# A change to a kernel

A Trainium2 kernel in Tile. Each change is traced through the code before it is run; then its result is given, and at the end why.

## The inputs

The reference program's inputs, by name, type and shape:

~~~text
x: float32 [4, 512, 512]
ctx_2048: float32 [4, 64, 512]
itok_Sx4_0_63: int32 [512, 4]
g_xattn: float32 [2]
g_ffn: float32 [2]
L0_xattn_desc_router: float32 [64, 512]
L0_xattn_W_q: float32 [512, 512]
L0_xattn_b_q: float32 [512]
L0_ffn_gate_w: float32 [32, 512]
L0_ffn_bias: float32 [32]
L0_ffn_w_gate: float32 [32, 256, 512]
L0_ffn_w_up: float32 [32, 256, 512]
L0_ffn_w_down: float32 [32, 512, 256]
L0_ffn_sg: float32 [256, 512]
L0_ffn_su: float32 [256, 512]
L0_ffn_sd: float32 [512, 256]
L1_ffn_router_w: float32 [8, 512]
L1_ffn_gate_w: float32 [8, 512, 352]
L1_ffn_up_w: float32 [8, 512, 352]
L1_ffn_down_w: float32 [8, 352, 512]
L1_ffn_s_gate_w: float32 [512, 704]
L1_ffn_s_gate_b: float32 [704]
L1_ffn_s_up_w: float32 [512, 704]
L1_ffn_s_up_b: float32 [704]
L1_ffn_s_down_w: float32 [704, 512]
L1_ffn_s_down_b: float32 [512]
~~~

## The kernel

This version passes the check below. Parts that the changes do not touch are left out, as marked.

~~~python
import math
from contextlib import ExitStack
import concourse.bass as bass
import concourse.tile as tile
from concourse import mybir
from concourse._compat import with_exitstack
from concourse.masks import make_identity
F32 = mybir.dt.float32
I32 = mybir.dt.int32
AF = mybir.ActivationFunctionType
ALU = mybir.AluOpType
AX = mybir.AxisListType
PSUM = bass.MemoryType.PSUM
DRAM = bass.MemoryType.DRAM
P = 128
B, S, D = 4, 512, 512
T = B * S
NT = T // P
TB = S // P
DC = D // P
N = 64
KSET = 4
HEADS = 16
HD = D // HEADS
E0, K0, I0, CAP = 32, 6, 256, 192
SCALE0 = 1.5
LIMIT0 = 10.0
HC = CAP - P
NT2 = 3 * E0 // 2
NSLOT = E0 * CAP
E1, I1 = 8, 352
# ... lines 32 to 37 stand in the diff
NW = 3
WROW = 2 * DC * I1
IS = [2 * P + P // 2, 3 * P]
GROUPS = [[TB * b + g for b in range(B)] for g in range(TB)]
EARLY = 2
PLACE = {t: (g, j) for g, ts in enumerate(GROUPS) for j, t in enumerate(ts)}
# ... lines 44 to 52 left out
def flamingo_gated(
    ctx: ExitStack,
    tc: tile.TileContext,
    x, xT, ctxs, kblk, vblk, itok, g_xattn, g_ffn,
    descT, w_q, b_q,
    gate0T, bias0, wgu0, wd0, wsgu0, wsd0,
    gate1T, wgu1, wd1, wsgu1a, wsgu1b, wsd1, sgb1, sub1, sdb1,
    out,
):
    nc = tc.nc
    V, A, G, PE = nc.vector, nc.scalar, nc.gpsimd, nc.tensor
    const = ctx.enter_context(tc.tile_pool(name="const", bufs=1))
    dram = ctx.enter_context(tc.tile_pool(name="dram", bufs=1, space=DRAM))
    sm = ctx.enter_context(tc.tile_pool(name="sm", bufs=2))
    work = ctx.enter_context(tc.tile_pool(name="work", bufs=2))
    ps_t = ctx.enter_context(tc.tile_pool(name="ps_t", bufs=2, space=PSUM))
    ps = ctx.enter_context(tc.tile_pool(name="ps", bufs=2, space=PSUM))
    h_dram = dram.tile([T, D + E0], F32, name="h_dram")
    y_dram = dram.tile([NSLOT + P, D], F32, name="y_dram")
    cnt_dram = dram.tile([(NT + 1) * E0, P], F32, name="cnt_dram")
    h4_dram = dram.tile([T, D], F32, name="h4_dram")
    slot_dram = dram.tile([E1 * T, 2], F32, name="slot_dram")
    y4_dram = dram.tile([2 * T, D], F32, name="y4_dram")
    xs = [const.tile([P, D], F32, name=f"x{t}") for t in range(NT)]
# ... lines 77 to 84 left out
    itok_sb = const.tile([P, TB, KSET], I32, name="itok_sb")
# ... lines 86 to 108 left out
    A.activation(gx, gx, AF.Tanh)
    A.activation(gf, gf, AF.Tanh)
    ident = const.tile([P, P], F32, name="ident")
    make_identity(nc, ident)
    ones = const.tile([P, P], F32, name="ones")
    V.memset(ones, 1.0)
    tri = const.tile([P, P], F32, name="tri")
    G.affine_select(
        out=tri, in_=ones, compare_op=ALU.is_gt, fill=0.0, base=0,
# ... lines 118 to 121 left out
    tokid = const.tile([P, NT], I32, name="tokid")
    G.iota(tokid, pattern=[[P, NT]], base=0, channel_multiplier=1)
# ... lines 124 to 132 left out
    G.iota(iota_i, pattern=[[1, N]], base=0, channel_multiplier=0)
# ... lines 134 to 147 left out
    G.iota(expert_i, pattern=[[2, NQ], [0, 3]], base=0, channel_multiplier=0)
# ... lines 149 to 154 left out
    G.iota(zrow_i, pattern=[[-3 * P, NQ], [-2 * P, 2]], base=NSLOT, channel_multiplier=1)
# ... lines 156 to 178 left out
    def exp_parts(e, c, m, q):
        magic = 12582912.0
# ... lines 181 to 208 left out
    before = ExitStack()
    ENG = mybir.EngineType
    before.enter_context(tc.manual_schedule(engines={ENG.PE, ENG.DVE, ENG.Activation}))
# ... lines 212 to 248 left out
    A.activation(mrow, pm, AF.Identity, accum_out=msum)
# ... lines 250 to 267 left out
    PARTS = [[0], [1], [2, 3]]
# ... lines 269 to 291 left out
    def pick1(u):
        na = len(PARTS[u])
        n = B * na
        a = sm12.tile([P, 5, n], F32, name=f"a1_{u}", tag="a1", bufs=2)
# ... lines 296 to 301 left out
        p, a0 = divmod(PARTS[u][0], 2)
# ... lines 303 to 322 left out
    def mix1(u):
# ... lines 324 to 333 left out
        def sums(kk, a):
# ... lines 335 to 362 left out
    def norm2(p):
        nm, ss, va, nb, _ = [norms2[p][:, j, :] for j in range(5)]
# ... lines 365 to 376 left out
    def logits2(p):
# ... lines 378 to 385 left out
        A.copy(lT[: 2 * E0, :], pl[: 2 * E0, :])
# ... lines 387 to 389 left out
        lgs[p] = sm12.tile([P, NP * E0], F32, name=f"lg{p}", tag="lg", bufs=2)
        A.copy(lgs[p], plt.rearrange("p k e -> p (k e)"))
# ... lines 392 to 395 left out
    sel2 = sm12.tile([P, B, TB, E0], F32, name="sel2")
    rows2 = sm12.tile([P, B, TB, E0], F32, name="rows2")
    G.memset(rows2[:, :, 0, :], 0.0)
    def gate2(p):
        lg, (w, u, z, c, m, q, _) = lgs[p], [chain[:, j, :] for j in range(7)]
        V.scalar_tensor_tensor(c, lg, -1.0, lg, ALU.mult, ALU.min)
        exp_parts(u, c, m, q)
        yield
# ... lines 404 to 411 left out
        V.scalar_tensor_tensor(w, lg, 0.0, w, ALU.max, ALU.add)
        yield
# ... lines 414 to 419 left out
        yield
# ... lines 421 to 424 left out
        V.tensor_scalar(
            sel, mr.rearrange("p (k a) e -> p k a e", a=2)[:, :, :, :E0], HIT, None, ALU.is_equal
# ... lines 427 to 432 left out
        yield
# ... lines 434 to 443 left out
        hd = h_dram.rearrange("(k j p) d -> p k j d", j=TB, p=P)
        for a in range(2):
            nc.sync.dma_start(out=hd[:, :, 2 * p + a, D:], in_=wts[:, :, a, :])
    def load_w0(w, wgu_d, wd_d):
        wgu = wbuf[w % NW][:, : 2 * DC * I0].rearrange("p (c i) -> p c i", c=DC)
        wd = wbuf[w % NW][:, 2 * DC * I0 :][:, : I0 // P * D].rearrange("p (c d) -> p c d", d=D)
        nc.sync.dma_start(out=wgu, in_=wgu_d)
        nc.sync.dma_start(out=wd, in_=wd_d)
        return wgu, wd
# ... lines 453 to 457 left out
    def shared0(g, wgu, wd, early):
        it = work.tile([P, I0 // P, S], F32, name=f"it0s_{g}", tag="it")
        for ic in range(I0 // P):
            pg = ps.tile([P, S], F32, name=f"pg0s_{g}_{ic}", tag="g")
            pu = ps.tile([P, S], F32, name=f"pu0s_{g}_{ic}", tag="u")
            for i0, p_ in ((0, pg), (I0, pu)):
                for c in range(DC):
                    PE.matmul(
# ... lines 466 to 471 stand in the diff
                A.mul(it[:, ic, :], pu, gf[:, 0:1])
                G.tensor_tensor(it[:, ic, :], it[:, ic, :], sg, ALU.mult)
                G.tensor_scalar(it[:, ic, :], it[:, ic, :], lim[:, 0:1], lim[:, 1:2], ALU.min, ALU.max)
            else:
                V.scalar_tensor_tensor(it[:, ic, :], sg, gf[:, 0:1], pu, ALU.mult, ALU.mult)
                V.tensor_scalar(it[:, ic, :], it[:, ic, :], lim[:, 0:1], lim[:, 1:2], ALU.min, ALU.max)
            yield
        for j, t in enumerate(GROUPS[g]):
            po = ps.tile([P, D], F32, name=f"po0s_{t}", tag="o")
            if early:
                PE.matmul(po, lhsT=ident, rhs=xs[t], start=True, stop=False)
            for ic in range(I0 // P):
                PE.matmul(
                    po, lhsT=it[:, ic, j * P : (j + 1) * P], rhs=wd[:, ic, :],
                    start=(ic == 0 and not early), stop=(ic == I0 // P - 1),
                )
            if early:
                A.copy(xs[t], po)
            else:
                V.tensor_tensor(xs[t], po, xs[t], ALU.add)
            yield
    def run(steps):
        for _ in steps:
            pass
    ws0 = load_w0(0, wsgu0, wsd0)
# ... lines 497 to 499 left out
    run(pick1(0))
    look1(1)
    next(mix[0])
    next(mix[0])
    score1(1)
    run(pick1(1))
    look1(2)
    next(mix[1])
    next(mix[1])
    pick = pick1(2)
    next(pick)
    norm2(0)
    turn2(0)
    run(pick)
    logits2(0)
    for _ in range(2):
        next(mix[2])
        next(mix[2])
    route0, route1 = gate2(0), gate2(1)
    early0, early1 = [shared0(g, *ws0, True) for g in range(EARLY)]
    next(early0)
    next(route0)
    norm2(1)
    next(early0)
    turn2(1)
    run(route0)
    logits2(1)
    run(early0)
    next(early1)
    next(early1)
    for _ in range(4):
        next(route1)
# ... lines 532 to 537 left out
    V.tensor_tensor(rows2, rows2, upto[:, :B, None, :].to_broadcast([P, B, TB, E0]), ALU.add)
    ptot = ps.tile([P, NT, E0], F32, name="ptot", tag="g")
    prior = rows2.rearrange("p k j e -> p (k j) e")
    PE.matmul(ptot[:, : NT - 1, :], lhsT=ones, rhs=prior[:, 1:, :], start=True, stop=True)
    PE.matmul(ptot[:, NT - 1, :], lhsT=ones, rhs=upto[:, B, :], start=True, stop=True)
    run(route1)
    pcnt = ps.tile([P, B, P], F32, name="pcnt", tag="u")
    for k in range(B):
        PE.matmul(pcnt[:, k, :], lhsT=sel2[:, k, :, :], rhs=tri1, start=True, stop=False)
        PE.matmul(pcnt[:, k, :], lhsT=rows2[:, k, :, :], rhs=ones, start=False, stop=True)
    counts = work.tile([P, B, P], F32, name="counts", tag="row", bufs=NROW)
    A.copy(counts, pcnt)
    nc.sync.dma_start(out=cnt_dram[: NT * E0, :].rearrange("(k p) t -> p k t", p=P), in_=counts)
    ppos = ps.tile([P, NT, E0], F32, name="ppos", tag="o")
    PE.matmul(ppos, lhsT=tri, rhs=sel2.rearrange("p k j e -> p (k j) e"), start=True, stop=False)
    PE.matmul(ppos, lhsT=ones, rhs=prior, start=False, stop=True)
    ended = flat[:, : NT * E0]
# ... lines 555 to 559 left out
    for r, h, s_, p_ in ((0, 0, 0, slice(0, P)), (2, 0, 1, slice(0, P)), (1, 1, 0, slice(0, HC)), (1, 1, 1, slice(HC, P))):
        V.scalar_tensor_tensor(
            lookf[p_, :, r], in_tile[p_, h, s_::2], float(E0), expert[p_, :, r], ALU.mult, ALU.add
        )
    look2 = const.tile([P, NT2], I32, name="look2")
    V.tensor_copy(look2, lookf.rearrange("p q r -> p (q r)"))
    tok2 = const.tile([P, NT2], F32, name="tok2")
    V.scalar_tensor_tensor(
        tok2, lookf.rearrange("p q r -> p (q r)"), float(P // E0), neg4e.rearrange("p q r -> p (q r)"),
# ... lines 569 to 571 left out
    get2 = const.tile([P, NT2], I32, name="get2")
    rows_of = const.tile([P, NT, 8], I32, name="rows_of")
# ... lines 574 to 576 left out
    back_, zrow_ = [
        v.rearrange("p q s -> p (q s)")[:, None, :].to_broadcast([P, NT, E0]) for v in (back, zrow)
    ]
    V.scalar_tensor_tensor(key2, ppos, float(P), back_, ALU.is_ge, ALU.mult)
    V.tensor_tensor(key2, key2, ppos, ALU.subtract)
    V.scalar_tensor_tensor(
        kept2, ppos, float(CAP), sel2.rearrange("p k j e -> p (k j) e"), ALU.is_lt, ALU.mult
# ... lines 584 to 586 left out
    run(early1)
    before.close()
    by_hand = ExitStack()
    by_hand.enter_context(tc.manual_schedule(engines={ENG.PE, ENG.DVE}))
    loop = ExitStack()
    loop.enter_context(tc.manual_schedule(engines={ENG.Pool, ENG.SP}))
    def views4(w):
        wgu = wbuf[w % NW][:, :WROW].rearrange("p (a c i) -> p a c i", a=2, c=DC)
        return wgu, wbuf[w % NW][:, WROW:].rearrange("p (c d) -> p c d", d=D)
    chunks = [(0, P), (P, P), (2 * P, I1 - 2 * P)]
# ... lines 597 to 609 stand in the diff
    def parts0(i):
        q, r = divmod(i, 3)
        if r == 1:
            return [(slice(0, HC), 2 * q), (slice(HC, P), 2 * q + 1)]
        return [(slice(0, P), 2 * q + r // 2)]
    def weights0(i):
        for _, e in parts0(i):
# ... lines 617 to 620 left out
    def find0(k):
        found[k] = work.tile([P, 4, P], F32, name=f"found{k}", tag="xn")
        for j, i in enumerate(FIND[k]):
            G.indirect_dma_start(
                out=found[k][:, j, :],
                out_offset=None,
                in_=cnt_dram[:, :],
                in_offset=bass.IndirectOffsetOnAxis(ap=look2[:, i : i + 1], axis=0),
                bounds_check=(NT + 1) * E0 - 1,
                oob_is_err=False,
            )
            yield
    def count0(k):
# ... lines 634 to 639 left out
        V.tensor_scalar(get2[:, c], tok, float(T - 1), None, ALU.min)
    def get0(i):
        rows0[i] = work.tile([P, D + E0], F32, name=f"xb{i}", tag="row", bufs=NROW)
        G.indirect_dma_start(
            out=rows0[i],
            out_offset=None,
            in_=h_dram[:, :],
            in_offset=bass.IndirectOffsetOnAxis(ap=get2[:, i : i + 1], axis=0),
            bounds_check=T - 1,
            oob_is_err=False,
# ... lines 650 to 653 left out
    def up0(i):
        xbT, xb = xbTs.pop(i), rows0.pop(i)
        gu = ps.tile([P, 2 * I0], F32, name=f"gu{i}", tag="g")
# ... lines 657 to 663 left out
        A.activation(sg[:, :I0], gu[:, :I0], AF.Silu)
# ... lines 665 to 669 left out
    def turn0(i):
        pt = ps.tile([P, I0 // P, P], F32, name=f"ptj{i}", tag="u")
# ... lines 672 to 675 left out
        A.copy(its[i], pt)
    def down0(i):
        it = its.pop(i)
        po = ps.tile([P, D], F32, name=f"pob{i}", tag="o")
# ... lines 680 to 688 left out
    def mean3(b):
        pmn = ps.tile([P, D], F32, name=f"pmn{b}", tag="o")
        h = slice(b % 2 * N, (b % 2 + 1) * N)
        PE.matmul(pmn, lhsT=inv_n[h, :], rhs=ctx_sb[h, b // 2, :], start=True, stop=True)
        for t in range(b * TB, (b + 1) * TB):
            n = N if t % TB == TB - 1 else P
# ... lines 695 to 697 left out
    for k in range(2):
        run(find0(k))
# ... lines 700 to 705 left out
    run(find0(2))
    k2 = sm12.tile([P, NT, 8], F32, name="k2")
    for t in range(NT):
        V.max(out=k2[:, t, :], in_=key2[:, t, :])
    V.tensor_scalar(rows_of, k2, -1.0, zrow[:, 0, 0:1], ALU.mult, ALU.add)
    some = [t for t in range(NT) if FETCH[t] < K0]
# ... lines 712 to 714 left out
    beyond = const.tile([P, 1], I32, name="beyond")
# ... lines 716 to 719 left out
    for i in range(NT2):
# ... lines 721 to 730 left out
        next(find, None)
# ... lines 732 to 734 left out
        elif i + 3 == NT2:
            ws0 = load_w0(1 + E0, wsgu0, wsd0)
        nc.sync.dma_start(out=y_dram[i * P : (i + 1) * P, :], in_=y)
        if i < B:
            mean3(i)
        if i == B:
            pov = ps.tile([P, len(some)], F32, name="pov", tag="o")
            PE.matmul(pov, lhsT=ones, rhs=over, start=True, stop=True)
            n_over = sm12.tile([P, 1], F32, name="n_over")
            V.tensor_reduce(n_over, pov, AX.X, ALU.add)
# ... lines 745 to 751 stand in the diff
    scope3 = ExitStack()
    between = scope3.enter_context(tc.tile_pool(name="between", bufs=1))
    TURN = [2, 0, 3, 1]
    FIRST = [2, 3, 0, 1]
    T2 = 2 * TB
    s4, mr4 = [[c4.tile([P, T2, E1 + 6], F32, name=f"{n}_{i}") for i in range(2)] for n in ("s4", "mr4")]
    v84, rep4 = [[c4.tile([P, T2, 8], F32, name=f"{n}_{i}") for i in range(2)] for n in ("v84", "rep4")]
    sel4 = [c4.tile([P, T2, E1], F32, name=f"sel4_{i}") for i in range(2)]
# ... lines 760 to 762 left out
    prior4 = c4.tile([P, NT + 1, E1], F32, name="prior4")
    G.memset(prior4[:, 0, :], 0.0)
    base_i = c4.tile([P, E1], I32, name="base_i")
    G.iota(base_i, pattern=[[-T, E1]], base=E1 * T, channel_multiplier=0)
    base4 = c4.tile([P, E1], F32, name="base4")
    G.tensor_copy(base4, base_i)
    ent = c4.tile([P, NT, 2, 2], F32, name="ent")
    ent_i = c4.tile([P, NT, 2], I32, name="ent_i")
    for i in range(2):
        for k in range(2):
            g, g2 = TURN[2 * i : 2 * i + 2]
            G.iota(
                ent_i[:, i * T2 : (i + 1) * T2, k].rearrange("p (g j) -> p g j", g=2),
                pattern=[[(g2 - g) * P, 2], [TB * P, TB]], base=1 + k * T + g * P, channel_multiplier=1,
            )
    G.tensor_copy(ent[:, :, :, 0], ent_i)
    cmask = c4.tile([P, N], F32, name="cmask")
    for h in range(2):
        G.affine_select(
            out=cmask[h * N : (h + 1) * N, :], in_=ones[h * N : (h + 1) * N, :N], compare_op=ALU.is_ge,
            fill=0.0, base=0, pattern=[[-1, N]], channel_multiplier=1,
        )
    gate1p = c4.tile([P, DC, 32], F32, name="gate1p")
    G.memset(gate1p, 0.0)
    G.tensor_copy(gate1p[:, :, :E1], gate1_sb)
    fold = c4.tile([P, E1], F32, name="fold")
# ... lines 789 to 791 left out
    tile_i = c4.tile([P, NT4], I32, name="tile_i")
    G.iota(
        tile_i[:, :NTS].rearrange("p (k w) -> p k w", w=NW), pattern=[[1, NTS // NW], [NTS // NW, NW]],
        base=0, channel_multiplier=0,
    )
    G.iota(tile_i[:, NTS:], pattern=[[1, NT4 - NTS]], base=NTS, channel_multiplier=0)
    stats4 = [c4.tile([P, 3, TB], F32, name=f"st4_{g}") for g in range(B)]
    def look4(t):
# ... lines 800 to 802 left out
        A.activation(
            sq, xs[t], AF.Square, bias=stats4[g][:, 1, j : j + 1], accum_out=stats4[g][:, 2, j : j + 1]
        )
    def fetch(t, k):
        yk = between.tile([P, D], F32, name=f"yk{t}_{k}", tag="yk", bufs=NYK)
        G.indirect_dma_start(
            out=yk,
            out_offset=None,
            in_=y_dram[:, :],
            in_offset=bass.IndirectOffsetOnAxis(ap=rows_of[:, t, k : k + 1], axis=0),
            bounds_check=NSLOT + P - 1,
            oob_is_err=False,
        )
        return yk
    def sums4():
        todo = [(t, k) for g in FIRST for t in GROUPS[g] for k in range(FETCH[t])]
        coming = [fetch(*todo[n]) for n in range(NYK)]
        for n, (t, k) in enumerate(todo):
            g, j = PLACE[t]
            if k < FETCH[t] - 1:
                V.tensor_tensor(xs[t], xs[t], coming.pop(0), ALU.add)
            else:
                V.scalar_tensor_tensor(
                    xs[t], xs[t], 1.0, coming.pop(0), ALU.mult, ALU.add, accum_out=stats4[g][:, 0, j : j + 1]
                )
                look4(t)
            if n + NYK < len(todo):
                coming.append(fetch(*todo[n + NYK]))
            yield
    def scales4(g, tag):
        a = sm4.tile([P, 2, TB], F32, name=f"va4_{tag}", tag="va4", bufs=3)
        V.tensor_scalar(a[:, 0, :], stats4[g][:, 2, :], 1.0 / D, EPS, ALU.mult, ALU.add)
        rs = rsqrt(a[:, 0, :], TB, f"ln4_{tag}")
        V.tensor_tensor(a[:, 1, :], stats4[g][:, 1, :], rs, ALU.mult)
        return rs, a[:, 1, :]
    rows4n = {}
# ... lines 839 to 850 stand in the diff
            PE.matmul(pl[32 * c : 32 * c + 32, :], lhsT=gate1p[:, c, :], rhs=lnT[g][:, c, :], start=True, stop=True)
        lT = work.tile([P, S], F32, name=f"lT4_{g}", tag="xn")
        A.copy(lT, pl)
        yield
        pl = ps_t.tile([P, TB, E1], F32, name=f"plt4_{g}", tag="pt")
        for j in range(TB):
            PE.matmul(pl[:, j, :], lhsT=lT[:, j * P : (j + 1) * P], rhs=fold, start=True, stop=True)
        def take():
            i, h = divmod(TURN.index(g), 2)
            h = slice(h * TB, (h + 1) * TB)
            s, v8, rep, mr, sel = [v[i][:, h] for v in (s4, v84, rep4, mr4, sel4)]
            V.tensor_copy(s[:, :, :E1], pl)
            for j in range(TB):
                V.max(out=v8[:, j, :], in_=s[:, j, :E1])
            V.tensor_copy(rep[:, :, :2], v8[:, :, :2])
            for j in range(TB):
                V.match_replace(out=mr[:, j, :], in_to_replace=rep[:, j, :], in_values=s[:, j, :], imm_value=HIT)
            V.tensor_scalar(sel, mr[:, :, :E1], HIT, None, ALU.is_equal)
            n = TURN.index(g) * TB
            for j in range(TB):
                V.tensor_tensor(prior4[:, n + j + 1, :], prior4[:, n + j, :], sel[:, j, :], ALU.add)
        yield take
    def places4(i):
        pos = ps.tile([P, T2, E1], F32, name=f"pos4_{i}", tag="u")
# ... lines 875 to 881 stand in the diff
            key, pos, -1.0, base4[:, None, :].to_broadcast([P, T2, E1]), ALU.mult, ALU.add
        )
        V.tensor_tensor(key, key, sel, ALU.mult)
        k8 = sm4.tile([P, T2, 8], F32, name=f"k84_{i}", tag="k84", bufs=1)
        for j in range(T2):
# ... lines 887 to 921 stand in the diff
    nc.sync.dma_start(out=ub_sb, in_=sub1)
# ... lines 923 to 933 stand in the diff
        for t in some:
            for k in range(FETCH[t], K0):
                V.tensor_tensor(xs[t], xs[t], fetch(t, k), ALU.add)
    by_hand.enter_context(tc.manual_schedule(engines={ENG.PE, ENG.DVE}))
    cneg = c4.tile([P, N], F32, name="cneg")
    V.tensor_scalar(cneg, cmask, 1.0, 10000.0, ALU.subtract, ALU.mult)
    inv_sqrt_hd = 1.0 / math.sqrt(HD)
    queries = []
    def query3():
        rs, nb = scales4(B - 1, "q")
        for j, t in enumerate(GROUPS[B - 1]):
            q = work.tile([P, D], F32, name=f"q{t}", tag="row", bufs=NROW)
            A.activation(q, xs[t], AF.Identity, bias=nb[:, j : j + 1], scale=rs[:, j : j + 1])
            queries.append(q)
    def stage3(pair):
        bs = pairs3[pair]
        last = GROUPS[B - 1][2 * pair : 2 * pair + 2]
        qs = queries[2 * pair : 2 * pair + 2]
        qT2 = work.tile([P, 2, DC, N], F32, name=f"qT{pair}", tag="xnT", bufs=3)
        qTs = [qT2[:, j] for j in range(2)]
        for qT, q, t in zip(qTs, qs, last):
            transposed(qT, q, f"ptq{t}", part=slice(P - N, P))
        yield
        at_, aT_ = [lnT[1 + 2 * pair][:, c : c + 2, :] for c in (0, 2)]
# ... lines 958 to 964 stand in the diff
                for cc in range(2):
                    c = 2 * half + cc
                    PE.matmul(
                        pq[j * N : (j + 1) * N, 4 * cc : 4 * cc + 4, :],
                        lhsT=qTs[j][:, c, :], rhs=kbs[j][:, c, :, :], start=True, stop=True,
                    )
            pqs.append(pq)
        yield
# ... lines 973 to 978 left out
        mx = sm.tile([P, HEADS], F32, name=f"mx{pair}", tag="mx")
        V.tensor_reduce(mx, at, AX.X, ALU.max)
        V.tensor_tensor(at, at, mx[:, :, None].to_broadcast([P, HEADS, N]), ALU.subtract)
        A.activation(at, at, AF.Exp)
        yield
# ... lines 984 to 986 left out
        yield
        for half in range(2):
            pt = ps_t.tile([P, 4, P], F32, name=f"pta{pair}_{half}", tag="pt")
# ... lines 990 to 992 left out
            A.copy(aT[:, 4 * half : 4 * half + 4, :], pt)
        pas = []
        for j, b in enumerate(bs):
            pa = ps.tile([P, D], F32, name=f"pa{b}", tag="o")
            for r in range(HEADS // 2):
                PE.matmul(
                    pa[N:P, r * 2 * HD : (r + 1) * 2 * HD],
                    lhsT=aT[:, r, j * N : (j + 1) * N], rhs=vbs[j][:, r, :, :], start=True, stop=True,
                )
            pas.append(pa)
        yield
        for t, pa in zip(last, pas):
# ... lines 1005 to 1010 left out
        yield
    def shared4(u, w, g, wd2=None):
        wgu, wd = views_s4(u, w)
        it = work.tile([P, 3, S], F32, name=f"it1_{u}_{g}", tag="it")
        for ic in range(3):
            pg = ps.tile([P, S], F32, name=f"pg1_{u}_{g}_{ic}", tag="g")
            pu = ps.tile([P, S], F32, name=f"pu1_{u}_{g}_{ic}", tag="u")
            parts = [(slice(0, P), slice(0, S))]
            if u == 0 and ic == 2:
                parts = [(slice(h * N, (h + 1) * N), slice(h * S // 2, (h + 1) * S // 2)) for h in range(2)]
            n = S // len(parts)
            i = slice(ic * P, min(ic * P + P, IS[u]))
            for a, p_ in enumerate((pg, pu)):
                for c in range(DC):
                    for m, k in parts:
                        PE.matmul(
                            p_[m, :n], lhsT=wgu[:, a, c, i], rhs=lnT[g][:, c, k], start=(c == 0), stop=(c == DC - 1)
                        )
            yield
            sg = work.tile([P, S], F32, name=f"sg1_{u}_{g}_{ic}", tag="sg")
            A.activation(sg[:, :n], pg[:, :n], AF.Silu, bias=gb_sb[:, u, ic : ic + 1])
            V.scalar_tensor_tensor(
                it[:, ic, :n], pu[:, :n], ub_sb[:, u, ic : ic + 1], sg[:, :n], ALU.add, ALU.mult
            )
            yield
        for j in range(TB // 2):
            two = (j, j + TB // 2)
            pos = [ps.tile([P, D], F32, name=f"po1_{u}_{g}_{k}", tag="o") for k in two]
            for po, k in zip(pos, two):
                last = 2 if u == 0 else 3
                for ic in range(last):
                    PE.matmul(
                        po, lhsT=it[:, ic, k * P : (k + 1) * P], rhs=wd[:, ic, :] if ic < 2 else wd2,
                        start=(ic == 0), stop=(ic == 2),
                    )
            if u == 0:
                for h, po in enumerate(pos):
                    h = slice(h * N, (h + 1) * N)
                    PE.matmul(po, lhsT=it[h, 2, j * P : (j + 1) * P], rhs=wd[h, 2, :], start=False, stop=True)
            for po, k in zip(pos, two):
                t = GROUPS[g][k]
                V.scalar_tensor_tensor(xs[t], po, gf[:, 1:2], xs[t], ALU.mult, ALU.add)
# ... lines 1053 to 1193 stand in the diff
            out_offset=None,
            in_=src[:, :],
            in_offset=bass.IndirectOffsetOnAxis(ap=idx, axis=0),
            bounds_check=n - 1,
# ... lines 1198 to 1227 stand in the diff
    nc.sync.dma_start(out=wd2, in_=wsd1[IS[0] + 2 * P :, :])
    half_db = d4.tile([P, D], F32, name="half_db")
    nc.sync.dma_start(out=half_db, in_=sdb1.partition_broadcast(P))
    V.tensor_scalar(half_db, half_db, gf[:, 1:2], 0.5, ALU.mult, ALU.mult)
    xrs, xrTs, xqs, sgs, its = {}, {}, {}, {}, {}
    B4 = P // 32
    def rows4(i):
        xrs[i] = work.tile([P, D], F32, name=f"xr{i}", tag="row", bufs=NROW)
        gather(xrs[i], h4_dram, gat4[:, i : i + 1], T)
    def in4(i):
        xrTs[i] = work.tile([P, DC, P], F32, name=f"xrT{i}", tag="xnT", bufs=3)
        x32 = work.tile([P, DC, B4, 32], F32, name=f"x32_{i}", tag="row", bufs=NROW)
        A.copy(x32, xrs.pop(i).rearrange("p (r c d) -> p c r d", r=B4, c=DC))
        transposed(xrTs[i], x32.rearrange("p c r d -> p (c r d)"), f"ptr{i}")
    def pair_rows4(i):
        rp = d4.tile([P, 2, D], F32, name=f"rp{i}", tag="rp", bufs=3)
        for j in range(2):
            gather(rp[:, j, :], h4_dram, gat4[:, i + j : i + j + 1], T)
# ... lines 1246 to 1259 left out
    def up4(i):
        (wgu, _), xbT = views4(at4[i]), xrTs.pop(i)
        pg = ps.tile([P, I1], F32, name=f"pgr{i}", tag="g")
        pu = ps.tile([P, I1], F32, name=f"pur{i}", tag="u")
        for a, p_ in enumerate((pg, pu)):
            for c in range(DC):
                PE.matmul(p_, lhsT=xbT[:, c, :], rhs=wgu[:, a, c, :], start=(c == 0), stop=(c == DC - 1))
        sg = work.tile([P, 512], F32, name=f"sgr{i}", tag="sg")
        A.activation(sg[:, :I1], pg, AF.Silu)
        V.scalar_tensor_tensor(sg[:, :I1], pu, slots[:, 1, i : i + 1], sg[:, :I1], ALU.mult, ALU.mult)
        sgs[i] = sg
    def turn4(i, tag="it"):
# ... lines 1272 to 1276 left out
        A.copy(it[:, 0:2, :], pt[:, 0:2, :])
        A.copy(it[: I1 - 2 * P, 2, :], pt[: I1 - 2 * P, 2, :])
        its[i] = it
    def down4(i):
        (_, wd), it = views4(at4[i]), its.pop(i)
        po = ps.tile([P, D], F32, name=f"por{i}", tag="o")
        for ic, (i0, ni) in enumerate(chunks):
            PE.matmul(po, lhsT=it[:ni, ic, :], rhs=wd[:ni, ic, :], start=(ic == 0), stop=(ic == 2))
        yr = work.tile([P, D], F32, name=f"yr{i}", tag="row", bufs=NROW)
        V.tensor_tensor(yr, po, half_db, ALU.add)
        d = G.indirect_dma_start(
            out=y4_dram[:, :],
            out_offset=bass.IndirectOffsetOnAxis(ap=put4[:, i : i + 1], axis=0),
            in_=yr,
            in_offset=None,
            bounds_check=2 * T - 1,
            oob_is_err=False,
        )
        tc.declare_no_dep(d.ins, group="y4", reason="rows are distinct")
        tc.add_to_no_dep_group("y4", d.ins)
    after = [shared4(1, W5, g, wd2) for g in range(B)]
# ... lines 1298 to 1300 left out
    in_order = ExitStack()
    in_order.enter_context(tc.manual_schedule(engines={ENG.Activation, ENG.Pool}))
    in4(0)
    up4(0)
    weights4(NW - 1)
# ... lines 1306 to 1308 left out
    turn4(0)
    for i in range(NTS):
        if i + 1 < NTS:
            up4(i + 1)
        if i + 2 < NTS:
            (in4 if i + 2 < BYPE else in4_blocks)(i + 2)
# ... lines 1315 to 1321 stand in the diff
        elif i + NW == NTS:
            load_shared4(1, W5)
        if i + 1 < NTS:
# ... lines 1325 to 1331 stand in the diff
            weights4(i)
            rows4(i)
            in4(i)
            up4(i)
            turn4(i, "xn")
            down4(i)
    for t in [t for ts in GROUPS for t in ts]:
        for k in range(2):
            yr = work.tile([P, D], F32, name=f"y4_{t}_{k}", tag="row", bufs=NROW)
            nc.sync.dma_start(out=yr, in_=y4_dram[k * T + t * P : k * T + (t + 1) * P, :])
            V.tensor_tensor(xs[t], xs[t], yr, ALU.add)
    for steps in after:
        run(steps)
def _host_layout(i):
# ... lines 1346 to 1358 left out
    def beside(g, u):
        return np.concatenate([t(g), t(u)], axis=-1)
    def by_chunk(v):
        v = np.asarray(v)
        v = np.concatenate([v[: IS[0]], v[IS[0] - P // 2 :]])
        return np.ascontiguousarray(v.reshape(2, 3, P).transpose(2, 0, 1))
    def shared1(part):
        return np.stack([k_major(np.asarray(i[f"L1_ffn_s_{n}_w"])[:, part]) for n in ("gate", "up")], axis=1)
    c = np.ascontiguousarray
    ctxs = np.asarray(i["ctx_2048"])
    kblk = np.zeros((B, 4, HD, DC, 4, N), ctxs.dtype)
    vblk = np.zeros((B, 2, N, HEADS // 2, 2, HD), ctxs.dtype)
    for j in range(4):
        kblk[:, j, :, :, j] = ctxs.reshape(B, N, DC, 4, HD)[:, :, :, j].transpose(0, 3, 2, 1)
    for j in range(2):
        vblk[:, j, :, :, j] = ctxs.reshape(B, N, HEADS // 2, 2, HD)[:, :, :, j]
    kblk = kblk.reshape(B, P, DC, 4, N)
    vblk = vblk.reshape(B, P, HEADS // 2, 2, HD)
    return {
        "x": c(np.asarray(i["x"]).reshape(T, D)),
        "xT": c(np.asarray(i["x"]).reshape(B, TB, P, DC, P).transpose(1, 4, 3, 0, 2).reshape(B, P, DC, S)),
        "ctx": c(ctxs),
        "kblk": c(kblk),
        "vblk": c(vblk),
# ... lines 1383 to 1387 left out
        "b_q": c(np.asarray(i["L0_xattn_b_q"]).reshape(DC, P).T),
# ... lines 1389 to 1395 left out
        "wgu1": c(
            np.stack([by_32(i["L1_ffn_gate_w"]), by_32(i["L1_ffn_up_w"])], axis=2).reshape(E1 * P, WROW)
# ... lines 1398 to 1401 left out
        "wsgu1a": shared1(slice(0, IS[0])),
        "wsgu1b": shared1(slice(IS[0], IS[0] + IS[1])),
        "wsd1": c(np.asarray(i["L1_ffn_s_down_w"])),
# ... lines 1405 to 1423 left out
~~~

## The check

Each version is built for the chip and then run in the instruction-level simulator with its race detector on. The run must end, and the outputs must be finite and agree with the reference within bounds. A version can fail by a data race, a semaphore race, a deadlock, NaN or inf, wrong values, a read of memory that it has not written, or a refusal by the build. The simulator fills memory that was never written with NaN and refuses most reads of bytes that still belong to an earlier tile. Tile gives a tile its slot at its first write; tiles of one tag take their slots in the order in which the code first writes them, while other ready work may be reordered; a deadlock over slots is found when the kernel is built. The race detector takes semaphore waits and drains, with what follows from them, as order. Queue order serves between TensorE's matmuls and transposes, except in the row-tile case below; on another engine it does not order a compute instruction's write after an earlier compute instruction's read, whatever the distance. It also counts as data races, when nothing orders them, two engines on one PSUM bank and 32-partition quadrant, reads included; two matmuls from different row tiles of one tiling mode into one bank and quadrant; and two Pool instructions in which different Q7 cores both read or both write the same 16 partitions, the cores being counted from each operand's start partition. A wait on an engine's compute instruction covers its earlier compute instructions. Most reads of SBUF or PSUM bytes last written under another tensor's name are refused, padding included.

## Change 1, to the kernel above

~~~diff
--- before.py
+++ after.py
@@ -32,6 +32,14 @@
 NT4 = (2 * T + E1 * (P - 1)) // P
 NTS = 2 * T // P + E1 // 2
 NCOL4 = E1 * T // P
+ORDER = """
+k*2 e2*2 s*5 e2*2 e2 s e2 s e2 s e2 s s*7
+e3*2 s*2 e3*2 n2*5 e3 s*2 e3 s*2 e3 s*2 e3 s*2
+t2*4 l2 d2 s*5 l2 s*4 d2*2 l2 q s*2 d2*2
+a0 a1 s*2 d2 a0 s*3 a0 d2*2 s*4 d2*2 a0 k a0 a1 s*6 a0 s*4 n0*5 t0*4 l0 d0
+a1 l0 s*3 d0 l0 a1 d0 s*4 a1 r0 a1 d0*2 n3*5 r0*4 s*4 d0 s*3 d0 s d0 s d0 s d0 s s*2
+r0*4 t3*4 n1*5 l3 t1*4 l3 l1 l3 l1 d3 l1 r1 d3*2 r1*8 d3*2 p*2 d3*3 p*2 d3*2 p w*2 d1*7 p d1 p*2 d1*2
+"""
 FETCH = [K0] * 9 + [5, 4, 3, 3, 3, 2, 2]
 NROW = 9
 NYK = 7
@@ -466,6 +474,8 @@
                         p_, lhsT=wgu[:, c, i0 + ic * P : i0 + (ic + 1) * P], rhs=lnT[g][:, c, :],
                         start=(c == 0), stop=(c == DC - 1),
                     )
+            if not early:
+                yield
             sg = work.tile([P, 512], F32, name=f"sg0s_{g}_{ic}", tag="sg")
             A.activation(sg, pg, AF.Silu)
             if early:
@@ -597,13 +607,13 @@
     def views_s4(u, w):
         gu, d = wbuf[w % NW][:, : 2 * DC * IS[u]], wbuf[w % NW][:, 2 * DC * IS[u] :]
         return gu.rearrange("p (a c i) -> p a c i", a=2, c=DC), d[:, : (3 - u) * D].rearrange("p (c d) -> p c d", d=D)
-    def load_shared4(u, w):
+    def load_shared4(u, w, q=nc.sync):
         wgu, wd = views_s4(u, w)
-        nc.sync.dma_start(out=wgu, in_=(wsgu1a, wsgu1b)[u])
-        nc.sync.dma_start(out=wd[:, 0:2, :], in_=wsd1[u * IS[0] :, :][: 2 * P, :].rearrange("(c p) d -> p c d", p=P))
+        q.dma_start(out=wgu, in_=(wsgu1a, wsgu1b)[u])
+        q.dma_start(out=wd[:, 0:2, :], in_=wsd1[u * IS[0] :, :][: 2 * P, :].rearrange("(c p) d -> p c d", p=P))
         if u == 0:
             for h in range(2):
-                nc.sync.dma_start(out=wd[h * N : (h + 1) * N, 2, :], in_=wsd1[2 * P : IS[0], :])
+                q.dma_start(out=wd[h * N : (h + 1) * N, 2, :], in_=wsd1[2 * P : IS[0], :])
     W4 = 2 + E0
     W5 = W4 + 1 + NTS
     weights, rows0, xbTs, sgs, its = {}, {}, {}, {}, {}
@@ -745,7 +755,6 @@
             V.tensor_copy(beyond, n_over)
         if i + 1 < NT2:
             turn0(i + 1)
-    load_shared4(0, W4)
     scope12.close()
     c4 = ctx.enter_context(tc.tile_pool(name="c4", bufs=1))
     sm4 = ctx.enter_context(tc.tile_pool(name="sm4", bufs=2))
@@ -839,12 +848,15 @@
     def norm4(g):
         rs, nb = scales4(g, f"d{g}")
         for j, t in enumerate(GROUPS[g]):
+            yield
             rows4n[t] = work.tile([P, D], F32, name=f"xn4_{t}", tag="row", bufs=NROW)
             A.activation(rows4n[t], xs[t], AF.Identity, bias=nb[:, j : j + 1], scale=rs[:, j : j + 1])
             A.dma_start(out=h4_dram[t * P : (t + 1) * P, :], in_=rows4n[t])
+        yield
     def turn_in4(g):
         for t in GROUPS[g]:
             transposed(cols(t), rows4n.pop(t), f"pt4_{t}")
+            yield
     def logits4(g):
         pl = ps.tile([P, S], F32, name=f"pl4_{g}", tag="u")
         for c in range(DC):
@@ -875,7 +887,9 @@
         PE.matmul(pos, lhsT=tri, rhs=sel4[i], start=True, stop=False)
         PE.matmul(pos, lhsT=ones, rhs=prior4[:, i * T2 : (i + 1) * T2, :], start=False, stop=True)
         return pos
-    def route4(i, pos):
+    def route4(i):
+        pos = places4(i)
+        yield
         s, v8, sel = s4[i], v84[i], sel4[i]
         key = sm4.tile([P, T2, E1], F32, name=f"key4_{i}", tag="key4", bufs=1)
         V.scalar_tensor_tensor(
@@ -887,35 +901,38 @@
             V.max(out=k8[:, j, :], in_=key[:, j, :])
         slot = sm4.tile([P, T2, 2], I32, name=f"slot4_{i}", tag="slot4")
         V.tensor_scalar(slot, k8[:, :, 0:2], -1.0, float(E1 * T), ALU.mult, ALU.add)
+        yield
         p = sm4.tile([P, T2, E1], F32, name=f"p4_{i}", tag="p4", bufs=1)
         a = sm4.tile([P, T2, E1], F32, name=f"a4_{i}", tag="a4", bufs=1)
         V.tensor_tensor(a, s[:, :, :E1], v8[:, :, 0:1].to_broadcast([P, T2, E1]), ALU.subtract)
         exp_neg(p.rearrange("p t e -> p (t e)"), a.rearrange("p t e -> p (t e)"), T2 * E1, "d")
+        yield
         V.tensor_tensor(p, p, sel, ALU.mult)
         r = sm4.tile([P, T2], F32, name=f"r4_{i}", tag="r4")
         V.tensor_reduce(r, p, AX.X, ALU.add)
         V.reciprocal(r, r)
         V.tensor_scalar(r, r, gf[:, 1:2], None, ALU.mult)
         V.tensor_tensor(p, p, r[:, :, None].to_broadcast([P, T2, E1]), ALU.mult)
-        tiles = [(g, j) for g in TURN[2 * i : 2 * i + 2] for j in range(TB)]
+        yield
         for k in range(2):
             V.tensor_tensor(a, key, k8[:, :, k : k + 1].to_broadcast([P, T2, E1]), ALU.is_equal)
             V.tensor_tensor(a, a, p, ALU.mult)
             V.tensor_reduce(ent[:, i * T2 : (i + 1) * T2, k, 1], a, AX.X, ALU.add)
-        def scatter():
-            for n in range(T2):
-                for k in range(2):
-                    d = G.indirect_dma_start(
-                        out=slot_dram[:, :],
-                        out_offset=bass.IndirectOffsetOnAxis(ap=slot[:, n, k : k + 1], axis=0),
-                        in_=ent[:, i * T2 + n, k, :],
-                        in_offset=None,
-                        bounds_check=E1 * T - 1,
-                        oob_is_err=False,
-                    )
-                    tc.declare_no_dep(d.ins, group="slot4", reason="slots are distinct")
-                    tc.add_to_no_dep_group("slot4", d.ins)
-        return scatter
+        yield
+        for n in range(T2):
+            for k in range(2):
+                d = G.indirect_dma_start(
+                    out=slot_dram[:, :],
+                    out_offset=bass.IndirectOffsetOnAxis(ap=slot[:, n, k : k + 1], axis=0),
+                    in_=ent[:, i * T2 + n, k, :],
+                    in_offset=None,
+                    bounds_check=E1 * T - 1,
+                    oob_is_err=False,
+                )
+                tc.declare_no_dep(d.ins, group="slot4", reason="slots are distinct")
+                tc.add_to_no_dep_group("slot4", d.ins)
+            if n % 2:
+                yield
     gb_sb = c4.tile([P, 2, 3], F32, name="gb_sb")
     ub_sb = c4.tile([P, 2, 3], F32, name="ub_sb")
     nc.sync.dma_start(out=gb_sb, in_=sgb1)
@@ -923,11 +940,11 @@
     def keys3(b):
         kb = between.tile([P, DC, 4, N], F32, name=f"kb{b}", tag="kb", bufs=2)
         vb = between.tile([P, HEADS // 2, 2, HD], F32, name=f"vb{b}", tag="vb", bufs=2)
-        nc.sync.dma_start(out=kb, in_=kblk[b])
-        nc.sync.dma_start(out=vb, in_=vblk[b])
+        A.dma_start(out=kb, in_=kblk[b])
+        A.dma_start(out=vb, in_=vblk[b])
         return kb, vb
     pairs3 = [(2 * pair, 2 * pair + 1) for pair in range(2)]
-    kv3 = {b: keys3(b) for b in pairs3[0]}
+    kv3 = {}
     loop.close()
     by_hand.close()
     with tc.If(nc.values_load(beyond[0:1, :], min_val=0, max_val=P * NT) > 0):
@@ -958,7 +975,7 @@
         at = at_.rearrange("p c (h k) -> p (c h) k", k=N)
         aT = aT_.rearrange("p c (r m) -> p (c r) m", m=P)
         pqs = []
-        kbs, vbs = zip(*[kv3[b] if b in kv3 else keys3(b) for b in bs])
+        kbs, vbs = zip(*[kv3[b] for b in bs])
         for half in range(2):
             pq = ps.tile([P, 8, N], F32, name=f"pq{pair}_{half}", tag="gu"[half])
             for j, b in enumerate(bs):
@@ -1053,141 +1070,6 @@
                 if u == 1:
                     nc.sync.dma_start(out=out[t * P : (t + 1) * P, :], in_=xs[t])
                 yield
-    queue = ExitStack()
-    queue.enter_context(tc.manual_schedule(engines={ENG.Pool, ENG.Activation}))
-    d0, d1, d2, d3 = dense = [shared4(0, W4, g) for g in range(B)]
-    att0, att1 = [stage3(pair) for pair in range(2)]
-    late2, late3 = [shared0(g, *ws0, False) for g in (2, 3)]
-    sums = sums4()
-    def step(gen, n=1):
-        for _ in range(n):
-            next(gen)
-    def more(n):
-        step(sums, n)
-    step(late2)
-    more(5)
-    step(late2)
-    for _ in range(TB):
-        step(late2)
-        more(1)
-    more(7)
-    step(late3)
-    more(2)
-    step(late3)
-    norm4(2)
-    for _ in range(TB):
-        step(late3)
-        more(2)
-    turn_in4(2)
-    lg2 = logits4(2)
-    step(lg2)
-    step(d2)
-    more(5)
-    take = next(lg2)
-    more(4)
-    step(d2, 2)
-    take()
-    query3()
-    more(2)
-    step(d2, 2)
-    step(att0)
-    step(att1)
-    more(2)
-    step(d2)
-    step(att0)
-    more(3)
-    step(att0)
-    step(d2, 2)
-    more(4)
-    step(d2, 2)
-    step(att0)
-    step(att0)
-    step(att1)
-    more(6)
-    step(att0)
-    more(4)
-    norm4(0)
-    turn_in4(0)
-    lg0 = logits4(0)
-    step(lg0)
-    step(d0)
-    step(att1)
-    take = next(lg0)
-    more(3)
-    step(d0)
-    take()
-    step(att1)
-    step(d0)
-    more(4)
-    step(att1)
-    pos = places4(0)
-    step(att1)
-    step(d0, 2)
-    norm4(3)
-    scatter0 = route4(0, pos)
-    more(4)
-    step(d0)
-    more(3)
-    for _ in range(TB):
-        step(d0)
-        more(1)
-    for _ in sums:
-        pass
-    scatter0()
-    turn_in4(3)
-    norm4(1)
-    lg3, lg1 = logits4(3), logits4(1)
-    step(lg3)
-    turn_in4(1)
-    take = next(lg3)
-    step(lg1)
-    take()
-    take = next(lg1)
-    step(d3)
-    take()
-    pos = places4(1)
-    step(d3, 2)
-    route4(1, pos)()
-    step(d3, 2)
-    total4 = ps.tile([P, E1], F32, name="total4", tag="o")
-    PE.matmul(total4, lhsT=ones, rhs=prior4[:, NT, :], start=True, stop=True)
-    plan = c4.tile([P, 2, E1], F32, name="plan")
-    magic = 12582912.0
-    ntl, first = plan[:, 0, :], plan[:, 1, :]
-    V.tensor_scalar(ntl, total4, 1.0 / P, 0.5 - 1.0 / (2 * P), ALU.mult, ALU.add)
-    V.tensor_scalar(ntl, ntl, magic, magic, ALU.add, ALU.subtract)
-    V.memset(first, 0.0)
-    step(d3, 3)
-    for e in range(1, E1):
-        V.tensor_tensor(first[:, e : e + 1], first[:, e - 1 : e], ntl[:, e - 1 : e], ALU.add)
-    eid = c4.tile([P, NT4], F32, name="eid")
-    same = c4.tile([P, NT4], F32, name="same")
-    tile_f = c4.tile([P, NT4], F32, name="tile_f")
-    tile_c = c4.tile([P, NT4], F32, name="tile_c")
-    V.tensor_copy(tile_f, tile_i)
-    V.tensor_copy(tile_c, tile_i)
-    part_f = c4.tile([P, 1], F32, name="part_f")
-    V.tensor_copy(part_f, tokid[:, 0:1])
-    V.tensor_scalar(eid, tile_f, first[:, 1:2], None, ALU.is_ge)
-    for e in range(2, E1):
-        V.scalar_tensor_tensor(eid, tile_f, first[:, e : e + 1], eid, ALU.is_ge, ALU.add)
-    used_f = c4.tile([P, 1], F32, name="used_f")
-    V.tensor_tensor(used_f, first[:, E1 - 1 :], ntl[:, E1 - 1 :], ALU.add)
-    used = c4.tile([P, 1], I32, name="used")
-    V.tensor_copy(used, used_f)
-    V.memset(same, 0.0)
-    V.tensor_tensor(same[:, NW:NTS], eid[:, NW:NTS], eid[:, : NTS - NW], ALU.is_equal)
-    V.tensor_scalar(eid, eid, float(P), part_f, ALU.mult, ALU.add)
-    wrow = c4.tile([P, NT4], I32, name="wrow")
-    V.scalar_tensor_tensor(wrow, same, float(4 * E1 * P), eid, ALU.mult, ALU.add)
-    run(d3)
-    V.tensor_scalar(ntl, ntl, -1.0, float(T // P), ALU.mult, ALU.add)
-    column, more = tile_f, c4.tile([P, NT4], F32, name="more")
-    for e in range(1, E1):
-        V.tensor_scalar(more, tile_c, first[:, e : e + 1], ntl[:, e - 1 : e], ALU.is_ge, ALU.mult)
-        V.tensor_tensor(column, column, more, ALU.add)
-    pick4 = c4.tile([P, NT4], F32, name="pick4")
-    V.tensor_scalar(pick4, column, part_f, None, ALU.is_equal)
     def gather(out_, src, idx, n):
         G.indirect_dma_start(
             out=out_,
@@ -1198,30 +1080,101 @@
             oob_is_err=False,
         )
     at4 = [W4 + 1 + i if i < NTS else W5 + 1 + (i - NTS) % 2 for i in range(NT4)]
+    wrow, gat4, put4 = [c4.tile([P, NT4], I32, name=n) for n in ("wrow", "gat4", "put4")]
+    used = c4.tile([P, 1], I32, name="used")
+    slots = c4.tile([P, 2, NT4], F32, name="slots")
     def weights4(i):
         wgu, wd = views4(at4[i])
         gather(wgu.rearrange("p a c i -> p (a c i)"), wgu1, wrow[:, i : i + 1], E1 * P)
         gather(wd.rearrange("p c d -> p (c d)"), wd1, wrow[:, i : i + 1], E1 * P)
-    for i in range(NW - 1):
-        weights4(i)
+    def plan4():
+        total4 = ps.tile([P, E1], F32, name="total4", tag="o")
+        PE.matmul(total4, lhsT=ones, rhs=prior4[:, NT, :], start=True, stop=True)
+        yield
+        plan = c4.tile([P, 2, E1], F32, name="plan")
+        magic = 12582912.0
+        ntl, first = plan[:, 0, :], plan[:, 1, :]
+        V.tensor_scalar(ntl, total4, 1.0 / P, 0.5 - 1.0 / (2 * P), ALU.mult, ALU.add)
+        V.tensor_scalar(ntl, ntl, magic, magic, ALU.add, ALU.subtract)
+        V.memset(first, 0.0)
+        for e in range(1, E1):
+            V.tensor_tensor(first[:, e : e + 1], first[:, e - 1 : e], ntl[:, e - 1 : e], ALU.add)
+        yield
+        eid, same, tile_f, tile_c = [c4.tile([P, NT4], F32, name=n) for n in ("eid", "same", "tile_f", "tile_c")]
+        V.tensor_copy(tile_f, tile_i)
+        V.tensor_copy(tile_c, tile_i)
+        part_f = c4.tile([P, 1], F32, name="part_f")
+        V.tensor_copy(part_f, tokid[:, 0:1])
+        V.tensor_scalar(eid, tile_f, first[:, 1:2], None, ALU.is_ge)
+        for e in range(2, E1):
+            V.scalar_tensor_tensor(eid, tile_f, first[:, e : e + 1], eid, ALU.is_ge, ALU.add)
+        yield
+        used_f = c4.tile([P, 1], F32, name="used_f")
+        V.tensor_tensor(used_f, first[:, E1 - 1 :], ntl[:, E1 - 1 :], ALU.add)
+        V.tensor_copy(used, used_f)
+        V.memset(same, 0.0)
+        V.tensor_tensor(same[:, NW:NTS], eid[:, NW:NTS], eid[:, : NTS - NW], ALU.is_equal)
+        V.tensor_scalar(eid, eid, float(P), part_f, ALU.mult, ALU.add)
+        V.scalar_tensor_tensor(wrow, same, float(4 * E1 * P), eid, ALU.mult, ALU.add)
+        yield
+        V.tensor_scalar(ntl, ntl, -1.0, float(T // P), ALU.mult, ALU.add)
+        column, more = tile_f, c4.tile([P, NT4], F32, name="more")
+        for e in range(1, E1):
+            V.tensor_scalar(more, tile_c, first[:, e : e + 1], ntl[:, e - 1 : e], ALU.is_ge, ALU.mult)
+            V.tensor_tensor(column, column, more, ALU.add)
+        pick4 = c4.tile([P, NT4], F32, name="pick4")
+        V.tensor_scalar(pick4, column, part_f, None, ALU.is_equal)
+        yield
+        tab4 = c4.tile([P, P, 2], F32, name="tab4")
+        nc.sync.dma_start(out=tab4, in_=slot_dram.rearrange("(c p) k -> c p k", p=P))
+        pslot = ps.tile([P, 2, NT4], F32, name="pslot", tag="u")
+        for k in range(2):
+            PE.matmul(pslot[:, k, :], lhsT=tab4[:, :, k], rhs=pick4, start=True, stop=True)
+        yield
+        V.tensor_copy(slots, pslot)
+        gatf, putf = column, pick4
+        V.tensor_scalar(gatf, slots[:, 0, :], 1.0, 1.0, ALU.max, ALU.subtract)
+        V.tensor_scalar(putf, gatf, float(T), -float(T), ALU.is_ge, ALU.mult)
+        V.tensor_tensor(gat4, gatf, putf, ALU.add)
+        yield
+        V.tensor_scalar(putf, slots[:, 0, :], 0.0, float(4 * T), ALU.is_equal, ALU.mult)
+        V.scalar_tensor_tensor(put4, slots[:, 0, :], -1.0, putf, ALU.add, ALU.add)
+        yield
+    queue = ExitStack()
+    queue.enter_context(tc.manual_schedule(engines={ENG.Pool, ENG.Activation}))
+    def logs(g):
+        lg = logits4(g)
+        next(lg)
+        yield
+        take = next(lg)
+        yield
+        take()
+        yield
+    def loads():
+        load_shared4(0, W4, A)
+        yield
+        for bs in pairs3:
+            kv3.update({b: keys3(b) for b in bs})
+            yield
+    def first_weights():
+        for i in range(NW - 1):
+            weights4(i)
+            yield
+    def query():
+        query3()
+        yield
+    does = {"s": sums4(), "p": plan4(), "k": loads(), "w": first_weights(), "q": query()}
+    for g in range(B):
+        does |= {f"d{g}": shared4(0, W4, g), f"n{g}": norm4(g), f"t{g}": turn_in4(g), f"l{g}": logs(g)}
+    for i in range(2):
+        does |= {f"a{i}": stage3(i), f"r{i}": route4(i), f"e{i + 2}": shared0(i + 2, *ws0, False)}
+    for what in ORDER.split():
+        what, _, n = what.partition("*")
+        for _ in range(int(n or 1)):
+            next(does[what])
+    for steps in does.values():
+        assert next(steps, None) is None
     queue.close()
-    step(d1, 7)
-    tab4 = c4.tile([P, P, 2], F32, name="tab4")
-    nc.sync.dma_start(out=tab4, in_=slot_dram.rearrange("(c p) k -> c p k", p=P))
-    pslot = ps.tile([P, 2, NT4], F32, name="pslot", tag="u")
-    for k in range(2):
-        PE.matmul(pslot[:, k, :], lhsT=tab4[:, :, k], rhs=pick4, start=True, stop=True)
-    slots = c4.tile([P, 2, NT4], F32, name="slots")
-    V.tensor_copy(slots, pslot)
-    gat4 = c4.tile([P, NT4], I32, name="gat4")
-    put4 = c4.tile([P, NT4], I32, name="put4")
-    gatf, putf = column, pick4
-    V.tensor_scalar(gatf, slots[:, 0, :], 1.0, 1.0, ALU.max, ALU.subtract)
-    V.tensor_scalar(putf, gatf, float(T), -float(T), ALU.is_ge, ALU.mult)
-    V.tensor_tensor(gat4, gatf, putf, ALU.add)
-    V.tensor_scalar(putf, slots[:, 0, :], 0.0, float(4 * T), ALU.is_equal, ALU.mult)
-    V.scalar_tensor_tensor(put4, slots[:, 0, :], -1.0, putf, ALU.add, ALU.add)
-    run(d1)
     scope3.close()
     d4 = ctx.enter_context(tc.tile_pool(name="d4", bufs=1))
     wd2 = d4.tile([P, D], F32, name="wd2")
@@ -1315,7 +1268,7 @@
         if i % 2 == 0 and BYPE + 4 <= i + 6 < NTS:
             pair_rows4(i + 6)
         if i + 1 == NTS:
-            step(after[0])
+            next(after[0])
         down4(i)
         if i + NW < NTS:
             weights4(i + NW)
@@ -1325,7 +1278,8 @@
             turn4(i + 1)
         if i + 3 == BYPE:
             in_order.close()
-    step(after[0], 3)
+    for _ in range(3):
+        next(after[0])
     by_hand.close()
     with tc.If(nc.values_load(used[0:1, :], min_val=0, max_val=NT4) > NTS):
         for i in range(NTS, NT4):
~~~

### Trace

1. The diff in order.
   - `ORDER`: a new string of generator names and counts.
   - `shared0`: one more yield per `ic` when not early; PSUM tags g and u stay live across it.
   - `load_shared4`: queue argument `q`; writes `wbuf[34 % 3]`. The SP call before `scope12.close()` is removed.
   - `norm4`, `turn_in4`: become generators; tag "row" (9 buffers) and `lnT`.
   - `route4`: a generator that calls `places4` itself (tag u) and issues the scatters in four pieces.
   - `keys3`: loads go from SP to ACT; tags "kb" and "vb" of `between`, 2 buffers each. `kv3` starts empty and `stage3` only looks it up.
   - The hand-written step list is replaced by `plan4`, `logs`, `loads`, `first_weights`, `query` and a loop over `ORDER`. `wrow`, `gat4`, `put4`, `used` and `slots` are created earlier.
   - `after[0]` is stepped with `next`, with the same counts.

2. Do the counts fit the generators? An excess `next` raises StopIteration.
   - `s`: 16+10+11+19+20 = 76. The sum of `FETCH` is 54+5+4+3+3+3+2+2 = 76.
   - `e2`, `e3`: 8 each. Two `ic` times two yields, plus four tiles, is 8.
   - `d0` to `d3`: 10 each. Three `ic` times two, plus four outputs, is 10.
   - `n`: 5 each (TB+1). `t`: 4 each. `l`: 3 each.
   - `r0`: 1+4+4 = 9, and `r1`: 1+8 = 9. Five yields plus four scatter yields is 9.
   - `p`: 2+2+1+1+2 = 8, with eight yields. `k`: 2+1 = 3. `w`: 2. `q`: 1.
   - `a0`, `a1`: 6 each, with six printed yields in `stage3`.
   The tracing loop finishes. `next(steps, None) is None` would also accept a bare yield, so it proves little, but the counts match by themselves.

3. Is any new name read before it is written? `wrow` is written by the fourth `p` and `w*2` follows the fifth. `pick4` is written at the fifth `p` and read at the sixth. `tab4` reads `slot_dram` at the sixth, after `r1*8` has traced all scatters. `gat4` and `put4` are complete at the eighth. The local name `more` in `plan4` shadows nothing it needs. `kv3[0]` and `kv3[1]` come from the second `k`, before `a0` looks them up; `kv3[2]` and `kv3[3]` come from the third `k`, before the second `a1`. This closes for tracing; slots remain.

4. Weight buffers. `W4` = 34 takes slot 1, `ws0` (w = 33) sits in slot 0, and the first routed weights, w = 35 and 36, take slots 2 and 0. `e3` ends long before `w`, so slot 0 is no longer read. Slot 1's earlier reader is expert weight w = 31, traced before `load_shared4(0, W4, A)`. No cycle there.

5. PSUM tags with two buffers. At the first `r0`, `d0` has taken three steps, so its `ic` = 1 `pu` is live; `pos` is the second u tile. The next `d0*2` consumes `pu` and then takes that buffer for `ic` = 2, and `r0*4` consumes `pos`. At the second `a1`, `pq1_1` holds one u buffer; `pl4_0` takes the other and is copied out in the same step, then `d0` takes it. The third `a1` follows and reads `pq`. For `r1`, one `pu` is live, and `d3*2` consumes it before taking another. `pslot` is taken when `d1` is in its output steps. These close.

6. Tag "row". `n2` takes four rows and `t2` reads them. `q` takes four, read by the first `a0` and `a1`. `n0` is drained by `t0`, `n3` by `t3`, and `n1` follows `t3`. At most four norm rows are waiting, under nine.

7. Tags "kb" and "vb", two buffers each. The second `k` runs `keys3(0)` and `keys3(1)`, filling both buffers of each tag. Line 4 of `ORDER` unrolls to `a0`(1), `a1`(1), `a0`(2), `a0`(3), `a0`(4), `k`(3), `a0`(5), `a1`(2). The segments of `stage3` are: (1) transposes of q; (2) `kbs, vbs = zip(...)` and the `pq` matmuls, which read `kbs`; (3) max and `Exp`; (4) lines 984 to 986; (5) the `pta` transposes, `A.copy(aT[:, 4 * half : 4 * half + 4, :], pt)` and the `pa` matmuls with `rhs=vbs[j][:, r, :, :]`; (6) the update of `xs`.
   - `kb2` and `kb3` wait for the `pq` matmuls of `a0`(2), which are earlier. Both "kb" buffers come free.
   - `vb2` is first written by `A.dma_start(out=vb, in_=vblk[b])` in `k`(3). Both "vb" buffers belong to `vb0` and `vb1`, whose readers are the `pa` matmuls of `a0`(5), traced after `k`(3).

8. Can `a0`(5) run before that DMA? Its `pa` matmuls take `lhsT=aT[:, r, j * N : (j + 1) * N]`, and `aT` is written by `A.copy` in the same segment, on ACT. The loop over `ORDER` runs under `queue.enter_context(tc.manual_schedule(engines={ENG.Pool, ENG.Activation}))`, so ACT keeps the written order. Does that cover a DMA issued there? The same call is used with `ENG.SP` for `loop`, an engine that does nothing but issue DMAs, so DMA issue is in the ordered stream. The Trainium skill, in the DMA page, states that a semaphore wait for a DMA is made on the issuing sequencer before dispatch and that DMA engines do not wait. Under this `manual_schedule`, a DMA on ACT that lacks its buffer holds back the ACT instructions behind it.
   The chain is: the `vb2` DMA needs the release of `vb0`; that release needs the `pa` matmuls of batch 0; those need `A.copy(aT)`; and that copy stands behind the `vb2` DMA on ACT. It is a closed cycle.

9. Could an omitted line open it? An extra yield in lines 973 to 978 or 984 to 986 would only push the `vbs` reads later. The `vbs` reads and the `aT` copy are printed, after the fourth visible yield. A third "vb" buffer is excluded by `bufs=2`. Before the change, `keys3(2)` was called inside `stage3(1)` at its second step, after `a0`(5) had been traced, and it issued on SP; both protections are gone.

10. The other new ACT loads: `k*2` comes first, when `kb` and `vb` have free buffers and slot 1's readers are older than everything in the queue. `norm4` stores follow their own activation on ACT. The scatters keep the `slot4` group. No other cycle appears.

11. Weighing. Counts, new names, PSUM tags and row buffers hold. The third `k` places the `vb2` load on ordered ACT ahead of the very copy that lets `vb0` be released. This does not depend on timing, and it is met while the build allocates slots, before any simulated access. The forecast is a deadlock found by the build.

Verdict before the run: it deadlocks (chance of passing: 5 in 100).

### Result

The version deadlocked.

~~~text
DeadlockException: Deadlock detected!
Tile vb2_3765 (needed by I-3767, InstDMACopy from kernel.py::944) is waiting for a slot of tag 'vb' of pool 'between' (bufs=2); all of that tag's slots are held by vb0_3169, vb1_3173.
Tile yk1_3_3857 (needed by I-3860, InstDMACopy from kernel.py::817) is waiting for a slot of tag 'yk' of pool 'between' (bufs=7); all of that tag's slots are held by yk12_0_3816, yk12_1_3821, yk12_2_3826, yk1_0_3831, yk1_1_3836, yk1_2_3841, yk8_5_3747.
If the tiles on a line above must be live at the same time, raise bufs= for their tag or give some of them another tag.
  line 1374, in kernel: with tile.TileContext(nc) as tc:
~~~

## Trying a fix

Steps 7 and 8 found this fault: `vb2` waits in the third `k` for the two buffers held by `vb0` and `vb1`, ahead of `a0`(5) on ACT. The `yk1_3` line follows from it: seven `yk` tiles await DVE steps behind `a0`(6).

~~~diff
--- before.py
+++ after.py
@@ -37,5 +37,5 @@
 e3*2 s*2 e3*2 n2*5 e3 s*2 e3 s*2 e3 s*2 e3 s*2
 t2*4 l2 d2 s*5 l2 s*4 d2*2 l2 q s*2 d2*2
-a0 a1 s*2 d2 a0 s*3 a0 d2*2 s*4 d2*2 a0 k a0 a1 s*6 a0 s*4 n0*5 t0*4 l0 d0
+a0 a1 s*2 d2 a0 s*3 a0 d2*2 s*4 d2*2 a0 a0 k a1 s*6 a0 s*4 n0*5 t0*4 l0 d0
 a1 l0 s*3 d0 l0 a1 d0 s*4 a1 r0 a1 d0*2 n3*5 r0*4 s*4 d0 s*3 d0 s d0 s d0 s d0 s s*2
 r0*4 t3*4 n1*5 l3 t1*4 l3 l1 l3 l1 d3 l1 r1 d3*2 r1*8 d3*2 p*2 d3*3 p*2 d3*2 p w*2 d1*7 p d1 p*2 d1*2
~~~

With `k` after `a0`(5), the `aT` copies precede the `vb2` and `vb3` loads on ACT, and the `pa` matmuls can release both buffers. The loads still precede the lookup in `a1`(2). All counts stay the same, and the `yk` queue should drain once `a0`(6) runs. No PSUM tag changes its order. The remaining risk is a second fault in the new step order, in lines left out, that this deadlock hid. Chance of passing: 85 in 100.

The patched version passed the check.

The run confirms that `k` after `a0`(5) removes the cycle over slots, and no second fault showed; the patched version was not run on a chip. The patch cures the fault, moves one entry of `ORDER`, and keeps the rest of the change, the ACT loads included. It gives up issuing the second pair's loads ahead of `a0`(5); the two "vb" buffers never allowed that for `vb2` and `vb3`, and the `kb` loads move only because they share the step. Four "vb" buffers could be another place to mend; that was not tried, and their space rests on left-out lines.

## Why change 1 failed

The deciding rule comes from code and message together: `manual_schedule(engines={ENG.Pool, ENG.Activation})` keeps Activation in written order with its DMAs included, and a new tile, when all of its tag's slots are held, waits until an earlier one of its tag is released. In the kernel before the change, `stage3(1)` called `keys3` in its second step, after `att0`'s fifth, and on `nc.sync`, so neither the place nor the queue held back the copies that its release needed.

On a chip. The build stops while the instructions are being ordered, so no program exists and nothing reaches a chip.

The trace in hindsight. The verdict of a deadlock found by the build was right. Steps 7 and 8 decided it and hold: the unrolled fourth line of `ORDER`, then the cycle. The recount gives 76 sums, 10 steps per dense generator, 9 per `route4`, 8 for `plan4` and 6 per `stage3`, as stated.

Step 8 inferred from `loop` with `ENG.SP` that an ordered engine's DMAs keep written order. The message agrees with that, and the pass of the patched version, which moves only `k`, supports it. Step 2 took six yields from the printed lines only, with parts of `stage3` left out. The patched version shows that there are at least six, since an excess `next` would raise StopIteration; the closing assert would accept one more bare yield, as step 2 says. Step 9 met the same gap by arguing from printed reads.

To carry over. When loads into a fully occupied tag move to an engine whose order is fixed by hand, unroll the order and check that every instruction of that engine needed to release the old tiles is written before the load.
